# Pacing of the layer 3 row gathers on the Pool DMA queue in attend3

A Trainium2 kernel in raw Bass, reviewed for correctness before it was run.

## The reference

~~~python
import numpy as np
import jax
import jax.numpy as jnp
def _softmax(x, axis=-1):
    return jax.nn.softmax(x, axis=axis)
def _gelu(x):
    return jax.nn.gelu(x, approximate=True)
def _silu(x):
    return jax.nn.silu(x)
def _sigmoid(x):
    return jax.nn.sigmoid(x)
def _layernorm(x, axis=-1, eps=1e-05):
    m = jnp.mean(x, axis=axis, keepdims=True)
    v = jnp.var(x, axis=axis, keepdims=True)
    return (x - m) / jnp.sqrt(v + eps)
def _scatter_add(tgt, idx, src, axis=0):
    return tgt.at[idx].add(src)
def _segment_sum(src, seg, n):
    return jax.ops.segment_sum(src, seg, n)
kernel_name = 'mk_gnn_preln_d4_gnn_r16_9c8155'
def setup_inputs(seed: int=0):
    np.random.seed(seed)
    _w = jnp.asarray
    def _rec_inputs():
        import jax
        import jax.numpy as jnp
        _gk = jax.random.key(seed)
        x = -0.0005121 + 1.001 * jax.random.normal(jax.random.fold_in(_gk, 1), (3125, 64), jnp.float32)
        src = jax.random.randint(jax.random.fold_in(_gk, 2), (100000,), 0, 3125, jnp.int32)
        dst = jax.random.randint(jax.random.fold_in(_gk, 3), (100000,), 0, 3125, jnp.int32)
        _o = jnp.argsort(dst, stable=True)
        src = src[_o]
        dst = dst[_o]
        edge_attr_64 = -8.16379e-05 + 0.999858 * jax.random.normal(jax.random.fold_in(_gk, 12), (100000, 64), jnp.float32)
        return (x, src, dst, edge_attr_64)
    x, src, dst, edge_attr_64 = _rec_inputs()
    def _L0_gnn_setup():
        import jax, jax.numpy as jnp
        import numpy as np
        NEG_SLOPE = 0.2
        def _gat_forward(atom_features, edges, W, a, merge_kernel):
            N = atom_features.shape[0]
            U = W.shape[-1]
            src, dst = (edges[:, 0], edges[:, 1])
            h = jnp.einsum('nf,hfu->nhu', atom_features, W)
            a_src = a[:, :U, 0]
            a_dst = a[:, U:, 0]
            alpha_src = jnp.einsum('nhu,hu->nh', h, a_src)
            alpha_dst = jnp.einsum('nhu,hu->nh', h, a_dst)
            scores = jax.nn.leaky_relu(alpha_src[src] + alpha_dst[dst], NEG_SLOPE)
            att = jnp.exp(jnp.clip(scores, -2.0, 2.0))
            att_sum = jax.ops.segment_sum(att, src, num_segments=N)
            att_norm = att / att_sum[src]
            msgs = h[dst] * att_norm[:, :, None]
            out = jax.ops.segment_sum(msgs, src, num_segments=N)
            merged = out.reshape(N, -1)
            return jax.nn.leaky_relu(merged @ merge_kernel, NEG_SLOPE)
        key = jax.random.key(seed)
        ks = jax.random.split(key, 6)
        N, E, F, U, H = (3125, 50000, 64, 64, 8)
        atom_features = jax.random.normal(ks[0], (N, F), dtype=jnp.float32)
        src = jnp.sort(jax.random.randint(ks[1], (E,), 0, N, dtype=jnp.int32))
        dst = jax.random.randint(ks[2], (E,), 0, N, dtype=jnp.int32)
        edges = jnp.stack([src, dst], axis=1)
        W = jax.random.normal(ks[3], (H, F, U), dtype=jnp.float32) * 0.1
        a = jax.random.normal(ks[4], (H, 2 * U, 1), dtype=jnp.float32) * 0.1
        merge_kernel = jax.random.normal(ks[5], (H * U, U), dtype=jnp.float32) * 0.05
        return {'atom_features': atom_features, 'edges': edges, 'W': W, 'a': a, 'merge_kernel': merge_kernel}
    _L0_gnn_all = _L0_gnn_setup()
    _L0_gnn_in = {k: v for k, v in _L0_gnn_all.items() if k in ('W', 'a', 'merge_kernel')}
    del _L0_gnn_all
    def _L1_gnn_setup():
        import jax, jax.numpy as jnp
        import numpy as np
        N_NODES = 6250
        N_EDGES = 78125
        D_IN = 64
        D_HID = 64
        D_OUT = 64
        def sage_conv(x, edge_index, w_l, b_l, w_r):
            src, dst = (edge_index[0], edge_index[1])
            n = x.shape[0]
            msg_sum = jax.ops.segment_sum(x[src], dst, num_segments=n)
            deg = jax.ops.segment_sum(jnp.ones((src.shape[0],), x.dtype), dst, num_segments=n)
            mean = msg_sum / jnp.maximum(deg, 1.0)[:, None]
            return mean @ w_l + b_l + x @ w_r
        key = jax.random.key(seed)
        ks = jax.random.split(key, 8)
        x = jax.random.normal(ks[0], (N_NODES, D_IN), dtype=jnp.float32)
        edge_index = jax.random.randint(ks[1], (2, N_EDGES), 0, N_NODES, dtype=jnp.int64)
        s1 = 1.0 / np.sqrt(D_IN)
        s2 = 1.0 / np.sqrt(D_HID)
        w1_l = jax.random.uniform(ks[2], (D_IN, D_HID), jnp.float32, -s1, s1)
        w1_r = jax.random.uniform(ks[3], (D_IN, D_HID), jnp.float32, -s1, s1)
        b1 = jax.random.uniform(ks[4], (D_HID,), jnp.float32, -s1, s1)
        w2_l = jax.random.uniform(ks[5], (D_HID, D_OUT), jnp.float32, -s2, s2)
        w2_r = jax.random.uniform(ks[6], (D_HID, D_OUT), jnp.float32, -s2, s2)
        b2 = jax.random.uniform(ks[7], (D_OUT,), jnp.float32, -s2, s2)
        return {'x': x, 'edge_index': edge_index, 'w1_l': w1_l, 'b1': b1, 'w1_r': w1_r, 'w2_l': w2_l, 'b2': b2, 'w2_r': w2_r}
    _L1_gnn_all = _L1_gnn_setup()
    _L1_gnn_in = {k: v for k, v in _L1_gnn_all.items() if k in ('w1_l', 'b1', 'w1_r', 'w2_l', 'b2', 'w2_r')}
    del _L1_gnn_all
    def _L2_gnn_setup():
        import jax, jax.numpy as jnp
        import numpy as np
        N_NODES = 6250
        N_EDGES = 100000
        D_IN = 64
        D_OUT = 64
        key = jax.random.key(seed)
        k_h, k_e, k_src, k_dst, k_w = jax.random.split(key, 5)
        h = jax.random.normal(k_h, (N_NODES, D_IN), dtype=jnp.float32)
        e = jax.random.normal(k_e, (N_EDGES, D_IN), dtype=jnp.float32)
        src = jax.random.randint(k_src, (N_EDGES,), 0, N_NODES, dtype=jnp.int32)
        dst = jax.random.randint(k_dst, (N_EDGES,), 0, N_NODES, dtype=jnp.int32)
        W = jax.random.normal(k_w, (D_OUT, 2 * D_IN), dtype=jnp.float32) * (1.0 / np.sqrt(2 * D_IN))
        b = jnp.zeros((D_OUT,), dtype=jnp.float32)
        return {'h': h, 'e': e, 'src': src, 'dst': dst, 'W': W, 'b': b}
    _L2_gnn_all = _L2_gnn_setup()
    _L2_gnn_in = {k: v for k, v in _L2_gnn_all.items() if k in ('W', 'b')}
    del _L2_gnn_all
    def _L3_gnn_setup():
        import jax, jax.numpy as jnp
        import numpy as np
        N, E, D, H = (3125, 31250, 64, 8)
        LN_EPS = 1e-05
        SM_EPS = 1e-16
        SLOPE = 0.2
        def layer_norm(x, g, b):
            mu = jnp.mean(x, axis=-1, keepdims=True)
            var = jnp.mean((x - mu) ** 2, axis=-1, keepdims=True)
            return (x - mu) * jax.lax.rsqrt(var + LN_EPS) * g + b
        key = jax.random.key(seed)
        ks = jax.random.split(key, 12)
        glorot = lambda k, shape: jax.random.normal(k, shape, jnp.float32) * np.sqrt(2.0 / (shape[0] + shape[-1]))
        return {'x': jax.random.normal(ks[0], (N, D), jnp.float32), 'edge_index': jax.random.randint(ks[1], (2, E), 0, N, jnp.int64), 'W_att': glorot(ks[2], (D, H * D)), 'att_src': glorot(ks[3], (H, D)), 'att_dst': glorot(ks[4], (H, D)), 'bias_att': jnp.zeros((D,), jnp.float32), 'W1': glorot(ks[5], (D, 2 * D)), 'b1': jnp.zeros((2 * D,), jnp.float32), 'W2': glorot(ks[6], (2 * D, D)), 'b2': jnp.zeros((D,), jnp.float32), 'ln1_g': jnp.ones((D,), jnp.float32), 'ln1_b': jnp.zeros((D,), jnp.float32), 'ln2_g': jnp.ones((D,), jnp.float32), 'ln2_b': jnp.zeros((D,), jnp.float32)}
    _L3_gnn_all = _L3_gnn_setup()
    _L3_gnn_in = {k: v for k, v in _L3_gnn_all.items() if k in ('W_att', 'att_src', 'att_dst', 'bias_att', 'W1', 'b1', 'W2', 'b2', 'ln1_g', 'ln1_b', 'ln2_g', 'ln2_b')}
    del _L3_gnn_all
    return {'x': x, 'src': src, 'dst': dst, 'edge_attr_64': edge_attr_64, 'L0_gnn_W': _L0_gnn_in['W'], 'L0_gnn_a': _L0_gnn_in['a'], 'L0_gnn_merge_kernel': _L0_gnn_in['merge_kernel'], 'L1_gnn_w1_l': _L1_gnn_in['w1_l'], 'L1_gnn_b1': _L1_gnn_in['b1'], 'L1_gnn_w1_r': _L1_gnn_in['w1_r'], 'L1_gnn_w2_l': _L1_gnn_in['w2_l'], 'L1_gnn_b2': _L1_gnn_in['b2'], 'L1_gnn_w2_r': _L1_gnn_in['w2_r'], 'L2_gnn_W': _L2_gnn_in['W'], 'L2_gnn_b': _L2_gnn_in['b'], 'L3_gnn_W_att': _L3_gnn_in['W_att'], 'L3_gnn_att_src': _L3_gnn_in['att_src'], 'L3_gnn_att_dst': _L3_gnn_in['att_dst'], 'L3_gnn_bias_att': _L3_gnn_in['bias_att'], 'L3_gnn_W1': _L3_gnn_in['W1'], 'L3_gnn_b1': _L3_gnn_in['b1'], 'L3_gnn_W2': _L3_gnn_in['W2'], 'L3_gnn_b2': _L3_gnn_in['b2'], 'L3_gnn_ln1_g': _L3_gnn_in['ln1_g'], 'L3_gnn_ln1_b': _L3_gnn_in['ln1_b'], 'L3_gnn_ln2_g': _L3_gnn_in['ln2_g'], 'L3_gnn_ln2_b': _L3_gnn_in['ln2_b']}
def reference(x, src, dst, edge_attr_64, L0_gnn_W, L0_gnn_a, L0_gnn_merge_kernel, L1_gnn_w1_l, L1_gnn_b1, L1_gnn_w1_r, L1_gnn_w2_l, L1_gnn_b2, L1_gnn_w2_r, L2_gnn_W, L2_gnn_b, L3_gnn_W_att, L3_gnn_att_src, L3_gnn_att_dst, L3_gnn_bias_att, L3_gnn_W1, L3_gnn_b1, L3_gnn_W2, L3_gnn_b2, L3_gnn_ln1_g, L3_gnn_ln1_b, L3_gnn_ln2_g, L3_gnn_ln2_b):
    import jax
    import jax.numpy as jnp
    def _L0_gnn_ref(atom_features, edges, W, a, merge_kernel):
        import jax, jax.numpy as jnp
        import numpy as np
        NEG_SLOPE = 0.2
        def _gat_forward(atom_features, edges, W, a, merge_kernel):
            N = atom_features.shape[0]
            U = W.shape[-1]
            src, dst = (edges[:, 0], edges[:, 1])
            h = jnp.einsum('nf,hfu->nhu', atom_features, W)
            a_src = a[:, :U, 0]
            a_dst = a[:, U:, 0]
            alpha_src = jnp.einsum('nhu,hu->nh', h, a_src)
            alpha_dst = jnp.einsum('nhu,hu->nh', h, a_dst)
            scores = jax.nn.leaky_relu(alpha_src[src] + alpha_dst[dst], NEG_SLOPE)
            att = jnp.exp(jnp.clip(scores, -2.0, 2.0))
            att_sum = jax.ops.segment_sum(att, src, num_segments=N)
            att_norm = att / att_sum[src]
            msgs = h[dst] * att_norm[:, :, None]
            out = jax.ops.segment_sum(msgs, src, num_segments=N)
            merged = out.reshape(N, -1)
            return jax.nn.leaky_relu(merged @ merge_kernel, NEG_SLOPE)
        return _gat_forward(atom_features, edges, W, a, merge_kernel)
    def _L1_gnn_ref(x, edge_index, w1_l, b1, w1_r, w2_l, b2, w2_r):
        import jax, jax.numpy as jnp
        import numpy as np
        N_NODES = 6250
        N_EDGES = 78125
        D_IN = 64
        D_HID = 64
        D_OUT = 64
        def sage_conv(x, edge_index, w_l, b_l, w_r):
            src, dst = (edge_index[0], edge_index[1])
            n = x.shape[0]
            msg_sum = jax.ops.segment_sum(x[src], dst, num_segments=n)
            deg = jax.ops.segment_sum(jnp.ones((src.shape[0],), x.dtype), dst, num_segments=n)
            mean = msg_sum / jnp.maximum(deg, 1.0)[:, None]
            return mean @ w_l + b_l + x @ w_r
        h = jax.nn.relu(sage_conv(x, edge_index, w1_l, b1, w1_r))
        return sage_conv(h, edge_index, w2_l, b2, w2_r)
    def _L2_gnn_ref(h, e, src, dst, W, b):
        import jax, jax.numpy as jnp
        import numpy as np
        N_NODES = 6250
        N_EDGES = 100000
        D_IN = 64
        D_OUT = 64
        n_nodes = h.shape[0]
        msg = h[src] * e
        summed = jax.ops.segment_sum(msg, dst, num_segments=n_nodes)
        cnt = jax.ops.segment_sum(jnp.ones((msg.shape[0],), msg.dtype), dst, num_segments=n_nodes)
        h_N = summed / jnp.maximum(cnt, 1.0)[:, None]
        h_total = jnp.concatenate([h, h_N], axis=1)
        return h_total @ W.T + b
    def _L3_gnn_ref(x, edge_index, W_att, att_src, att_dst, bias_att, W1, b1, W2, b2, ln1_g, ln1_b, ln2_g, ln2_b):
        import jax, jax.numpy as jnp
        import numpy as np
        N, E, D, H = (3125, 31250, 64, 8)
        LN_EPS = 1e-05
        SM_EPS = 1e-16
        SLOPE = 0.2
        def layer_norm(x, g, b):
            mu = jnp.mean(x, axis=-1, keepdims=True)
            var = jnp.mean((x - mu) ** 2, axis=-1, keepdims=True)
            return (x - mu) * jax.lax.rsqrt(var + LN_EPS) * g + b
        n = x.shape[0]
        h = (x @ W_att).reshape(n, H, D)
        a_src = jnp.einsum('nhc,hc->nh', h, att_src)
        a_dst = jnp.einsum('nhc,hc->nh', h, att_dst)
        loops = jnp.arange(n, dtype=edge_index.dtype)
        src = jnp.concatenate([edge_index[0], loops])
        dst = jnp.concatenate([edge_index[1], loops])
        e = a_src[src] + a_dst[dst]
        e = jnp.where(e > 0, e, SLOPE * e)
        m = jax.ops.segment_max(e, dst, num_segments=n)
        e = jnp.exp(e - m[dst])
        s = jax.ops.segment_sum(e, dst, num_segments=n)
        alpha = e / (s[dst] + SM_EPS)
        msg = alpha[:, :, None] * h[src]
        out = jax.ops.segment_sum(msg, dst, num_segments=n)
        att_out = out.mean(axis=1) + bias_att
        x1 = layer_norm(att_out + x, ln1_g, ln1_b)
        ff = jax.nn.relu(x1 @ W1 + b1) @ W2 + b2
        return layer_norm(ff + x1, ln2_g, ln2_b)
    edge_index = jnp.stack([src, dst])
    edge_index_t = jnp.stack([src, dst], axis=1)
    h = jnp.maximum(_layernorm(x, axis=-1), 0.0)
    x = x + _L0_gnn_ref(h, edge_index_t, L0_gnn_W, L0_gnn_a, L0_gnn_merge_kernel)
    h = jnp.maximum(_layernorm(x, axis=-1), 0.0)
    x = x + _L1_gnn_ref(h, edge_index, L1_gnn_w1_l, L1_gnn_b1, L1_gnn_w1_r, L1_gnn_w2_l, L1_gnn_b2, L1_gnn_w2_r)
    h = jnp.maximum(_layernorm(x, axis=-1), 0.0)
    x = x + _L2_gnn_ref(h, edge_attr_64, src, dst, L2_gnn_W, L2_gnn_b)
    h = jnp.maximum(_layernorm(x, axis=-1), 0.0)
    x = x + _L3_gnn_ref(h, edge_index, L3_gnn_W_att, L3_gnn_att_src, L3_gnn_att_dst, L3_gnn_bias_att, L3_gnn_W1, L3_gnn_b1, L3_gnn_W2, L3_gnn_b2, L3_gnn_ln1_g, L3_gnn_ln1_b, L3_gnn_ln2_g, L3_gnn_ln2_b)
    return x
_drawn_inputs = setup_inputs
def setup_inputs(seed=0):
    import zlib
    import numpy as np
    out = dict(_drawn_inputs(seed))
    spreads = {'L2_gnn_b': (0.0, 0.1),
     'L3_gnn_bias_att': (0.0, 0.1),
     'L3_gnn_b1': (0.0, 0.1),
     'L3_gnn_b2': (0.0, 0.1),
     'L3_gnn_ln1_g': (1.0, 0.2),
     'L3_gnn_ln1_b': (0.0, 0.1),
     'L3_gnn_ln2_g': (1.0, 0.2),
     'L3_gnn_ln2_b': (0.0, 0.1)}
    factors = {'L3_gnn_att_src': 8.0, 'L3_gnn_att_dst': 8.0}
    for name, (base, spread) in spreads.items():
        noise = np.random.default_rng([zlib.crc32(name.encode()), seed]).standard_normal(out[name].shape)
        drawn = base * np.exp(spread * noise) if base else spread * noise
        out[name] = jnp.asarray(drawn.astype(out[name].dtype))
    for name, factor in factors.items():
        out[name] = (out[name] * factor).astype(out[name].dtype)
    return out
~~~

## The kernel before

This version passed the check below.

Parts that the change does not touch are left out, as marked.

~~~python
import math
from contextlib import ExitStack
import concourse.bass as bass
from concourse import mybir
from concourse.bass import OrderedEngineSet
F32 = mybir.dt.float32
BF16 = mybir.dt.bfloat16
F16 = mybir.dt.float16
I32 = mybir.dt.int32
ALU = mybir.AluOpType
ACT = mybir.ActivationFunctionType
AX = mybir.AxisListType
N, E, F, H = 3125, 100000, 64, 8
P = 125
W = N // P
T = 4
U = 8
G = E // (P * T)
ROWS = 100
EACH = E // ROWS
HALVES = EACH // (P * T)
HF = H * F
D = 25
V = N // D
KV = G + V - 1
UV = 12
CW = 26 * D
FAR = 1.0e30
AT_ONCE = 2
HELD = 4
EARLY = 2
EXTRA = 2
WIDE = 112
BATCH = 16
DEEP = 6
TILE = 128
TILES = (E + TILE - 1) // TILE
LAST = E - (TILES - 1) * TILE
TB = (TILES + TILE - 1) // TILE
RING = 12
HOTS = 8
IN_ACC = 8
REST = 2
PACK = 16
BLK = 128
J = 16
NW = W * BLK // J
STEPS3 = TILES + NW - 1
KJ = -(-STEPS3 // PACK) * PACK
STEPS = 4
GROUP = 4
AHEAD = 16
HERE = 16
WEIGHTS = 4
AT_LOAD = 4
SCORED, JOINED, SETTLED = 4, 7, 10
BLOCKS = [(0, 7), (7, 6), (13, 6), (19, 6)]
WIDEST = 7
PAIR = 2
IN_BANK = 4
ZS = 6
RAWS = 4
LOWEST = math.exp(-4.0)
PART = 64
NP = -(-TILES // PART)
RING3 = 320
R3 = F + 1 + H
E_PAD = TILES * TILE
STEPS2 = TILES + W - 1
KT = -(-STEPS2 // PACK) * PACK
class Own:
    def __init__(self, eng, sem):
        self.eng, self.sem, self.n = eng, sem, 0
    def __call__(self, instruction):
        self.n += 1
        instruction.then_inc(self.sem, 1)
        self.eng.wait_ge(self.sem, self.n)
def rounds(nc, eng, step, load, steps, u):
    last = steps // u - 1
    def one_round(q):
        if load:
            values = load(q)
            for j in range(u):
                step(q, j, values[j])
        else:
            for j in range(u):
                step(q, j)
    one_round(0)
    with nc.Fori(1, last, 1, engines=OrderedEngineSet([eng.engine]), hint_back_edge=True) as q:
        one_round(q)
    one_round(last)
def early(q, j, n):
    return isinstance(q, int) and q == 0 and j < n
def over(ap, shape):
    return ap.to_broadcast(list(shape))
class SharedSems:
    def __init__(self, nc, stack, n):
        self.nc, self.used = nc, 0
        self.all = [stack.enter_context(nc.semaphore(f"shared{i}")) for i in range(n)]
        assert [x.num for x in self.all] == list(range(self.all[0].num, self.all[0].num + n))
    def reset(self):
        if self.used:
            first = self.all[0].num
            self.nc.all_engine_barrier(sems_to_clear=range(first, first + self.used))
        self.used = 0
    def take(self):
        self.used += 1
        return self.all[self.used - 1]
class Scope:
    def __init__(self, nc, stack, tag, shared=None):
        self.nc, self.stack, self.tag, self.shared = nc, stack, tag, shared
        if shared:
            shared.reset()
    def sb(self, name, shape, dt=F32):
        return self.stack.enter_context(self.nc.sbuf_tensor(f"{self.tag}_{name}", shape, dt))
    def ps(self, name, shape=(128, 512)):
        return self.stack.enter_context(self.nc.psum_tensor(f"{self.tag}_{name}", list(shape), F32))
    def sem(self, name):
        return self.shared.take()
    def sems(self, name, n):
        return [self.sem(f"{name}{i}") for i in range(n)]
    def pool_dma_sems(self, name, n):
        return [self.stack.enter_context(self.nc.semaphore(f"{self.tag}_{name}{i}")) for i in range(n)]
def keep_windows(v, windows, table):
    each = table.shape[1]
    for i in range(4):
        last = v.tensor_copy(table[32 * i:32 * i + 1, :], windows[32 * i:32 * i + 1, i * each:(i + 1) * each])
    return last
class Unpack:
    def __init__(self, nc, engine, kind, words, count):
        self.nc, self.engine, self.kind, self.words, self.count, self.last = nc, engine, kind, words, count, -1
    def window(self, k):
        assert k == self.last + 1
        self.last = k
        each = self.words.shape[1]
        row, i = 32 * (k // each), k % each
        if i % AT_LOAD == 0:
            _, self.values = self.nc.values_load_multi_w_load_instructions(
                self.words[row:row + 1, i:i + AT_LOAD], engines=[self.kind], min_val=0, max_val=self.count - 1,
                skip_runtime_bounds_check_because="the table holds windows, which are under count")
        return self.values[i % AT_LOAD]
    def place(self, k, window, ring):
        low, high = max(0, k - self.count + 1) // ring, min(k, TILES - 1) // ring
        if low == high:
            place = window * -1 + (k - low * ring)
        else:
            past = self.engine.snap(window * -1 + (k - high * ring))
            place = past + (past < 0) * ring
        return self.engine.snap(place).with_bounds(min_val=0, max_val=ring - 1)
def norm_scratch(s):
    s.mean, s.var, s.root = s.sb("mean", [P, W]), s.sb("var", [P, W]), s.sb("root", [P, W])
    s.cen, s.sq = s.sb("cen", [P, W, F]), s.sb("sq", [P, W, F])
    s.var_ready, s.root_ready, s.norms = s.sem("var_ready"), s.sem("root_ready"), 0
def layer_norm(nc, own, s, x, y, relu=True):
    v = nc.vector
    own(v.tensor_reduce(s.mean[:, :], x, AX.X, ALU.add))
    own(v.tensor_scalar(s.mean[:, :], s.mean[:, :], 1.0 / F, None, ALU.mult))
    own(v.tensor_tensor(s.cen[:, :, :], x, over(s.mean[:, :].unsqueeze(2), (P, W, F)), ALU.subtract))
# ... lines 159 to 174 left out
def set_up(nc, m, io):
    with ExitStack() as stack:
# ... lines 177 to 196 left out
        @block.gpsimd
        def _(pool):
            own = Own(pool, made)
            g = nc.gpsimd
            own(g.memset(m.ident[:, :], 0.0))
# ... lines 202 to 479 left out
def attend(nc, m, tag):
    blocks = [(p, w0, n) for p in range(0, H, PAIR) for w0, n in BLOCKS]
    steps = [(b, w) for b in range(len(blocks)) for w in range(W)]
    with ExitStack() as stack:
# ... lines 484 to 512 left out
        def _(sp):
# ... lines 514 to 531 left out
            for k, (b, w) in enumerate(steps):
                load_raw(k)
                if w == RAWS and b + 1 < len(blocks):
                    load_near(b + 1)
        @block.gpsimd
        def _(pool):
            g = nc.gpsimd
            g.memset(value[:, :, :], 0.0).then_inc(blank, 1)
            pool.wait_ge(blank, 1)
            g.memset(value[F:F + 1, :, F:F + 1], 1.0).then_inc(blank, 1)
            pool.wait_ge(blank, 2)
            def gather(b):
                p, w0, n = blocks[b]
                here = m.gathered[:, w0:w0 + n, :]
                pool.wait_ge(shared, b + 1)
                if p == 0:
                    g.tensor_tensor(here, share[:, 0, 0:n, :], share[:, 1, 0:n, :], ALU.add).then_inc(gathered, 1)
                    return
                g.tensor_tensor(here, here, share[:, 0, 0:n, :], ALU.add).then_inc(kept, 1)
                pool.wait_ge(kept, b - len(BLOCKS) + 1)
                g.tensor_tensor(here, here, share[:, 1, 0:n, :], ALU.add).then_inc(gathered, 1)
            for k, (b, w) in enumerate(steps):
                pool.wait_ge(raw_in[k % RAWS], 32 * (k // RAWS + 1))
                if k >= 2:
                    pool.wait_ge(count_ready, k - 1)
                n = count(k)
                g.tensor_copy(laid[k % 2][:, 0:n * P].rearrange("p (b v d) -> p b v d", b=n, d=D),
                              raw[k % RAWS][:, 0:n * P].rearrange("p (v b d) -> p b v d", b=n, d=D)).then_inc(laid_out, 1)
                if b and w == 5:
                    gather(b - 1)
            gather(len(blocks) - 1)
        @block.vector
        def _(dve):
# ... lines 565 to 603 left out
            for k, (b, w) in enumerate(steps):
                weigh(k)
                if k + 3 < len(steps):
                    add(k + 3)
                if b and w == 4:
                    divide(b - 1)
            divide(len(blocks) - 1)
        @block.scalar
        def _(act):
# ... lines 613 to 638 left out
            for k, (b, w) in enumerate(steps):
                if k + 1 < len(steps):
                    bend(k + 1)
                rise(k)
                if b and w == 0:
                    evict(b - 1)
            evict(len(blocks) - 1)
        @block.tensor
        def _(pe):
# ... lines 648 to 660 left out
            def add_up(k):
                b, w = steps[k]
                n = PAIR * count(k)
                pe.wait_ge(weighed, k + 1)
                if w == 0 and b:
                    pe.wait_ge(evicted, b)
                for c in range(-(-n // IN_BANK)):
# ... lines 668 to 686 left out
            for k, (b, w) in enumerate(steps):
                if k + 1 < len(steps):
                    turn_counts(k + 1)
                add_up(k)
                if b and w == 2:
                    heads(b - 1)
            heads(len(blocks) - 1)
class Counts:
    def __init__(self, nc, stack, m):
# ... lines 696 to 712 left out
        self.counts_in = [stack.enter_context(nc.semaphore(f"counts_in{i}")) for i in range(HELD + EXTRA)]
    def grow(self, nc, stack):
        each = AT_ONCE * V // W * CW
        extra = [stack.enter_context(nc.sbuf_tensor(f"counts_extra{i}", [128, each], F32)) for i in range(EXTRA)]
# ... lines 717 to 729 left out
def count_sum(nc, m, tag, turn_no, with_tiles=False):
# ... lines 731 to 733 left out
    with ExitStack() as stack:
# ... lines 735 to 743 left out
        if tiles:
            @block.gpsimd
            def _(pool):
                tiles.gpsimd(pool)
        @block.sync
        def _(sp):
            room = held.room(turn_no)
            for c, x in enumerate(order):
                if c == HELD and tiles:
                    tiles.sp(sp)
                if c >= room:
                    sp.wait_ge(sums_ready, c - room + 1)
                if x in held.loads and (c >= EARLY if turn_no == 0 else c >= room - 1):
                    held.load(sp, x)
        @block.vector
        def _(dve):
            nc.vector.memset(h_one[:, :, F:F + 1], 1.0)
            nc.vector.tensor_copy(h_one[:, :, 0:F], m.h[:, :, :]).then_inc(h_ready, 1)
            for c, (w, n) in enumerate(chunks):
                if c == 2 and tiles:
                    tiles.find_finish(dve)
                if c == 4 and tiles:
                    tiles.select(dve)
                if c == 6 and tiles:
                    tiles.relate(dve)
                dve.wait_ge(turned, c + 1)
# ... lines 770 to 779 left out
        def _(pe):
# ... lines 781 to 790 left out
            for c, x in enumerate(order):
# ... lines 792 to 801 left out
                if c:
                    turn(c - 1)
                if tiles and c == 3:
                    tiles.count_finished(pe)
                if tiles and c == 5:
                    tiles.pick_keys(pe)
            turn(len(chunks) - 1)
class Tiles:
# ... lines 810 to 822 left out
    def used(self, b):
        return min(TILE, TILES - TILE * b)
    def gpsimd(self, pool):
        g = self.nc.gpsimd
        g.memset(self.src_i[:, :, :], 0).then_inc(self.cleared, 1)
# ... lines 828 to 899 left out
def tile_sum(nc, m, tag, edge_attr):
    rounds_n, batches = -(-STEPS2 // U), (TILES + U - 1) // U
    with ExitStack() as stack:
# ... lines 903 to 936 left out
        @block.gpsimd
        def _(pool):
            nc.gpsimd.memset(zeros[:, :], 0.0).then_inc(zeroed, 1)
            windows3.gpsimd(pool)
            for b in range(batches):
                if b >= RING:
                    pool.wait_ge(sums_ready, finished(b))
                for t in range(tiles_of(b)):
                    k = U * b + t
                    pool.indirect_dma_start(rows[:, b % RING, t, :], None, m.hidden_rows[:, :],
                                            bass.IndirectOffsetOnAxis(ap=m.tile_src[:, k:k + 1], axis=0)
                                            ).then_inc(rows_in[b % RING], 16)
# ... lines 949 to 1117 left out
class Windows3:
# ... lines 1119 to 1141 left out
    def used(self, b):
        return min(TILE, TILES - TILE * b)
    def gpsimd(self, pool):
        g = self.nc.gpsimd
        g.memset(self.dst_i[:, :, :], -1).then_inc(self.cleared, 1)
# ... lines 1147 to 1274 left out
def tables3(nc, m):
    with ExitStack() as stack:
# ... lines 1277 to 1341 left out
            sp.wait_ge(values_ready, 1)
            for lo, hi in ((0, WIDE), (WIDE, P)):
                sp.dma_start(m.node_values[:, :].rearrange("(w p) c -> p w c", p=P)[lo:hi, :, :], m.values3[lo:hi, :, :]).then_inc(written, 16)
            sp.dma_start(m.node_loop[:, :].rearrange("(w p) h -> p w h", p=BLK), loop[:, :, :]).then_inc(written, 16)
            sp.wait_ge(copied, chunks)
            sp.dma_start(m.turned3[:, :], h_turned[:, :]).then_inc(written, 16)
            sp.wait_ge(written, 112)
        @block.gpsimd
        def _(pool):
            pool.wait_ge(values_ready, 1)
            for w in range(W):
                pool.indirect_dma_start(m.firsts[:, :], bass.IndirectOffsetOnAxis(ap=m.first_edge[:, w:w + 1], axis=0),
                                        m.values3[:, w, :], None).then_inc(m.scattered, 16)
def part_tiles(p):
    return min(PART, TILES - PART * p)
def attend3(nc, m):
    groups = -(-STEPS3 // STEPS)
    with ExitStack() as stack:
        s = Scope(nc, stack, "l3", m.shared)
        rows = s.sb("rows", [TILE, RING3, R3])
        att = s.sb("att", [TILE, RING3, H])
        hot = [s.sb(f"hot{i}", [TILE, STEPS, H, J]) for i in range(3)]
        step_att, here = s.sb("step_att", [TILE, AHEAD, STEPS, H]), s.sb("here", [TILE, HERE, J])
        factor = s.sb("factor", [TILE, KJ])
        key_i = [s.sb(f"key_i{i}", [PART, TILE], I32) for i in range(3)]
        key, same, gate = s.sb("key", [PART, TILE]), s.sb("same", [PART, TILE]), s.sb("gate", [PART, H * TILE + 1])
        of_values = m.values3[:, :, :].rearrange("p w c -> p (w c)")
        in_first, in_last = of_values[0:PART, 0:TILE], of_values[0:PART, TILE:2 * TILE]
        raw = s.sb("raw", [PART, TILE, 2 * H])
        z, spare = s.sb("z", [PART, H, TILE]), s.sb("spare", [TILE, H * TILE])
        near = spare[0:PART, :].rearrange("p (h e) -> p h e", h=H)
        loop_in, found = (spare[0:NW // 2, i * 2 * BLK:(i + 1) * 2 * BLK].rearrange("w (a j h) -> w a j h", a=2, h=H)
                          for i in range(2))
        loop_att = spare[0:NW // 2, 4 * BLK:6 * BLK].rearrange("w (a h j) -> w a h j", a=2, h=H)
        top_out = raw[:, 0:TILE // 2, :].rearrange("p e (a h) -> p (e a) h", a=2)
        pack = s.sb("pack", [PART, 4, H])
        first_last = s.sb("first_last", [PART, 2, H])
        last_keys, equal = s.sb("last_keys", [H, PART + 1]), s.sb("equal", [H, 2 * PART + 2])
        ends, ends_max = s.sb("ends", [H, 2 * PART + 1]), s.sb("ends_max", [H, 2 * PART + 1])
        change, shrink = s.sb("change", [H, 1]), s.sb("shrink", [H, 1])
        tile_first = s.sb("tile_first", [PART, NP, 2 * H])
        select = s.sb("select", [H, H, J])
        far_ps = s.ps("far_ps", (128, 2, 512))
        top = far_ps[0:PART, :, :].rearrange("p c (h e) -> p (c h) e", e=TILE)
        att_ps, small_ps = s.ps("att_ps"), s.ps("small_ps")
        sum_ps = [s.ps(f"sum_ps{i}") for i in range(4)]
        own_sem = s.sem("dve_step")
        first_in, firsts_in, found_in = s.pool_dma_sems("pool", 3)
        keys_in, keys_blank, raw_in, loops_in = s.sems("keys_in", 3), s.sem("keys_blank"), s.sem("raw_in"), s.sem("loops_in")
        keyed, top_begun, far_ready, packed = s.sem("keyed"), s.sem("top_begun"), s.sem("far_ready"), s.sem("packed")
        chained, change_ready, shrink_ready, ends_ready = (s.sem(n) for n in ("chained", "change_ready", "shrink_ready", "ends_ready"))
        back, top_ready, top_copied, top_written = (s.sem(n) for n in ("back", "top_ready", "top_copied", "top_written"))
        z_ready, exp_ready, att_turned, att_ready = (s.sem(n) for n in ("z_ready", "exp_ready", "att_turned", "att_ready"))
        hot_ready, sums_ready, acc_ready = (s.sem(n) for n in ("hot_ready", "sums_ready", "acc_ready"))
        here_ready, step_ready = s.sem("here_ready"), s.sem("step_ready")
        less_ready, loop_exp, loop_turned, select_ready = (s.sem(n) for n in ("less_ready", "loop_exp", "loop_turned", "select_ready"))
        rows_in, base = m.rows_in, list(m.rows_base)
        block = stack.enter_context(nc.Block())
        def landed(b):
            return rows_in[b % RING], base[b % RING] + 16 * U * (b // RING) + 16 * min(U, TILES - U * b)
        def key_buffer(p):
            return p % 2 if p + 1 < NP else 2
        def steps_of(g):
            return range(STEPS * g, min(STEPS * g + STEPS, STEPS3))
        def part_groups(p):
            return range(PART * p // STEPS, PART * (p + 1) // STEPS if p + 1 < NP else groups)
        @block.sync
        def _(sp):
            def load_keys(p):
                if p + 1 == NP:
                    sp.wait_ge(keys_blank, 1)
                elif p >= 2:
                    sp.wait_ge(keyed, p - 1)
                n, to = part_tiles(p), key_buffer(p)
                first = PART * TILE * p
                whole = n if p + 1 < NP else n - 1
                sp.dma_start(key_i[to][0:whole, :], m.dst[first:first + whole * TILE].rearrange("(t e) -> t e", e=TILE)
                             ).then_inc(keys_in[to], 16)
                if whole < n:
                    sp.dma_start(key_i[to][whole:n, 0:LAST], m.dst[E - LAST:E].rearrange("(t e) -> t e", t=1)
                                 ).then_inc(keys_in[to], 16)
            def load_raw(p):
                n, first = part_tiles(p), PART * TILE * p
                sp.dma_start(raw[0:n, :, :], m.firsts[first:first + n * TILE, :].rearrange("(t e) c -> t e c", e=TILE)
                             ).then_inc(raw_in, 16)
            load_keys(0)
            load_keys(1)
            sp.wait_ge(m.scattered, 16 * W)
            load_raw(0)
            for p in range(NP):
                if p + 2 < NP:
                    load_keys(p + 2)
                n, first = part_tiles(p), PART * TILE * p
                sp.wait_ge(top_copied, p + 1)
                sp.dma_start(m.reference[first:first + n * TILE, :].rearrange("(t e) h -> t e h", e=TILE), top_out[0:n]
                             ).then_inc(top_written, 16)
                sp.wait_ge(top_written, 16 * (p + 1))
                if p + 1 < NP:
                    load_raw(p + 1)
            sp.dma_start(spare[0:NW // 2, 0:2 * BLK].rearrange("w (a c) -> w a c", a=2),
                         m.node_loop.rearrange("(a w j) h -> w a (j h)", a=2, j=J)).then_inc(loops_in, 16)
        @block.gpsimd
        def _(pool):
            nc.gpsimd.memset(key_i[2][:, :], -1).then_inc(keys_blank, 1)
            def tile_firsts(p, landed):
                n = part_tiles(p)
                pool.indirect_dma_start(tile_first[0:n, p, :], None, m.node_values[:, :],
                                        bass.IndirectOffsetOnAxis(ap=m.first_tile[0:n, p:p + 1], axis=0)).then_inc(landed, 16)
            tile_firsts(0, first_in)
            for t in range(TILES):
                if t == PART:
                    for p in range(1, NP):
                        tile_firsts(p, firsts_in)
                if t >= RING3 and t % 8 == 0:
                    pool.wait_ge(sums_ready, (t + 7 - RING3 + NW - 1) // STEPS + 1)
                if t and t % (REST * U) == 0:
                    pool.wait_ge(*landed(t // U - 1))
                pool.indirect_dma_start(rows[:, t % RING3, :], None, m.table3[:, :],
                                        bass.IndirectOffsetOnAxis(ap=m.tile_src[:, t:t + 1], axis=0)
                                        ).then_inc(rows_in[t // U % RING], 16)
            pool.wait_ge(top_written, 16 * NP)
            for c in range(2 * J):
                pool.indirect_dma_start(found[:, c // J, c % J, :], None, m.reference[:, :],
                                        bass.IndirectOffsetOnAxis(ap=m.found_index[:, c // J, c % J:c % J + 1], axis=0)
                                        ).then_inc(found_in, 16)
        @block.vector
        def _(dve):
            own, v = Own(dve, own_sem), nc.vector
            unpack = Unpack(nc, nc.vector, mybir.EngineType.DVE, m.words3, NW)
            def score(p):
                n = part_tiles(p)
                N_ = slice(0, n)
                dve.wait_ge(keys_in[key_buffer(p)], 16 * (p // 2 + 1) if p + 1 < NP else 32)
                v.tensor_copy(key[N_, :], key_i[key_buffer(p)][N_, :]).then_inc(keyed, 1)
                dve.wait_ge(keyed, p + 1)
                own(v.tensor_tensor(same[N_, 1:TILE], key[N_, 1:TILE], key[N_, 0:TILE - 1], ALU.is_equal))
                own(v.tensor_scalar(gate[N_, 0:H * TILE].rearrange("p (h e) -> p h e", h=H),
                                    over(same[N_, :].unsqueeze(1), (n, H, TILE)), -1.0, FAR, ALU.add, ALU.mult))
                dve.wait_ge(raw_in, 16 * (p + 1))
                if p == 0:
                    dve.wait_ge(first_in, 16)
                elif p == 1:
                    dve.wait_ge(firsts_in, 16 * (NP - 1))
                own(v.tensor_scalar(in_first[N_, :], key[N_, :], key[N_, 0:1], -FAR, ALU.not_equal, ALU.mult))
                own(v.tensor_scalar(in_last[N_, :], key[N_, :], key[N_, TILE - 1:TILE], -FAR, ALU.not_equal, ALU.mult))
                own(v.tensor_copy(raw[N_, 0, 0:H], tile_first[N_, p, 0:H]))
                for h in range(H):
                    last = v.tensor_tensor_scan(near[N_, h, :], same[N_, :], raw[N_, :, h], 0.0, ALU.mult, ALU.add)
                own(last)
                dve.wait_ge(far_ready, p + 1)
                far = far_ps[N_, :, :].rearrange("p c (h e) -> p (c h) e", e=TILE)
                own(v.tensor_tensor(z[N_, :, :], far, near[N_, :, :], ALU.add))
                own(v.scalar_tensor_tensor(z[N_, :, :], z[N_, :, :], 0.2, z[N_, :, :], ALU.mult, ALU.max))
                v.tensor_tensor(top[N_, :, :], z[N_, :, :], raw[N_, :, H:2 * H].rearrange("p e h -> p h e"),
                                ALU.max).then_inc(top_begun, 1)
                dve.wait_ge(top_begun, p + 1)
                flat = far_ps[N_, :, :].rearrange("p c e -> p (c e)")
                own(v.tensor_tensor_scan(flat, gate[N_, 0:H * TILE], flat, -FAR, ALU.add, ALU.max))
                own(v.tensor_tensor_scan(flat[:, ::-1], gate[N_, 1:H * TILE + 1][:, ::-1], flat[:, ::-1], -FAR,
                                         ALU.add, ALU.max))
                v.tensor_copy(pack[N_, 0, :], top[N_, :, 0])
                v.tensor_copy(pack[N_, 1, :], top[N_, :, TILE - 1])
                v.tensor_copy(pack[N_, 2, :], over(key[N_, 0:1], (n, H)))
                v.tensor_copy(pack[N_, 3, :], over(key[N_, TILE - 1:TILE], (n, H))).then_inc(packed, 1)
            def join(p):
                n = part_tiles(p)
                dve.wait_ge(chained, p + 1)
                got = small_ps[0:H, 0:4 * PART].rearrange("p (a t) -> p a t", a=4)
                own(v.tensor_copy(last_keys[:, 1:n + 1], got[:, 3, 0:n]))
                v.tensor_tensor(equal[:, 1:2 * n:2], got[:, 2, 0:n], last_keys[:, 0:n], ALU.is_equal)
                v.tensor_tensor(equal[:, 2:2 * n + 1:2], got[:, 2, 0:n], last_keys[:, 1:n + 1], ALU.is_equal)
                v.tensor_copy(ends[:, 1:2 * n:2], got[:, 0, 0:n])
                own(v.tensor_copy(ends[:, 2:2 * n + 1:2], got[:, 1, 0:n]))
                own(v.tensor_scalar(equal[:, 1:2 * n + 1], equal[:, 1:2 * n + 1], -1.0, FAR, ALU.add, ALU.mult))
                own(v.memset(equal[:, 2 * n + 1:2 * n + 2], -FAR))
                own(v.tensor_tensor_scan(ends_max[:, 0:2 * n + 1], equal[:, 0:2 * n + 1], ends[:, 0:2 * n + 1], -FAR,
                                         ALU.add, ALU.max))
                own(v.tensor_copy(change[:, :], ends[:, 0:1]))
                v.tensor_tensor_scan(ends[:, 0:2 * n + 1][:, ::-1], equal[:, 1:2 * n + 2][:, ::-1],
                                     ends_max[:, 0:2 * n + 1][:, ::-1], -FAR, ALU.add, ALU.max).then_inc(ends_ready, 1)
                dve.wait_ge(ends_ready, p + 1)
                v.tensor_tensor(change[:, :], change[:, :], ends[:, 0:1], ALU.subtract).then_inc(change_ready, 1)
                own(v.tensor_copy(last_keys[:, 0:1], last_keys[:, n:n + 1]))
            def settle(p):
                n = part_tiles(p)
                N_ = slice(0, n)
                dve.wait_ge(back, p + 1)
                own(v.tensor_copy(first_last[N_, :, :], small_ps[N_, 4 * PART:4 * PART + 2 * H].rearrange("p (a h) -> p a h", a=2)))
                own(v.tensor_copy(ends[:, 0:1], ends[:, 2 * n:2 * n + 1]))
                if p:
                    _, values = nc.values_load_multi_w_load_instructions(
                        m.start_step[0:1, p - 1:p], engines=[mybir.EngineType.DVE], min_val=0, max_val=KJ - 1,
                        skip_runtime_bounds_check_because="a tile's last step is under KJ - 1")
                    own(v.scalar_tensor_tensor(factor[:, bass.ds(values[0], 1)], small_ps[:, 4 * PART + 2 * H:4 * PART + 2 * H + 1],
                                               m.mask3[:, p:p + 1], m.unmask3[:, p:p + 1], ALU.mult, ALU.add))
                for a, inside in enumerate((in_first, in_last)):
                    own(v.tensor_tensor(near[N_, :, :], over(inside[N_, :].unsqueeze(1), (n, H, TILE)),
                                        over(first_last[N_, a, :].unsqueeze(2), (n, H, TILE)), ALU.add))
                    last = v.tensor_tensor(top[N_, :, :], near[N_, :, :], top[N_, :, :], ALU.max)
                    if a == 0:
                        own(last)
                last.then_inc(top_ready, 1)
                dve.wait_ge(top_ready, p + 1)
                v.tensor_tensor(z[N_, :, :], z[N_, :, :], top[N_, :, :], ALU.subtract).then_inc(z_ready, 1)
            def build(g):
                if g >= 3:
                    dve.wait_ge(sums_ready, g - 2)
                o, n = STEPS * g % HERE, len(steps_of(g))
                if o == 0:
                    ahead = min(HERE, KJ - STEPS * g)
                    v.tensor_tensor(here[:, 0:ahead, :], over(m.rel3[:, STEPS * g:STEPS * g + ahead].unsqueeze(2), (TILE, ahead, J)),
                                    over(m.window_iota[:, :].unsqueeze(1), (TILE, ahead, J)), ALU.is_equal).then_inc(here_ready, 1)
                    dve.wait_ge(here_ready, STEPS * g // HERE + 1)
                dve.wait_ge(step_ready, g + 1)
                v.tensor_tensor(hot[g % 3][:, 0:n, :, :], over(here[:, o:o + n, :].unsqueeze(2), (TILE, n, H, J)),
                                over(step_att[:, g % AHEAD, 0:n, :].unsqueeze(3), (TILE, n, H, J)), ALU.mult).then_inc(hot_ready, 1)
            def accumulate(g):
                dve.wait_ge(sums_ready, g + 1)
                for k in steps_of(g):
                    i = k - STEPS * g
                    if k:
                        dve.wait_ge(acc_ready, k)
                    window = m.acc[:, bass.ds(unpack.window(k), 1), :].rearrange("p a f -> p (a f)")
                    v.scalar_tensor_tensor(window, window, factor[:, k:k + 1], sum_ps[g % 4][:, i * (F + 1):(i + 1) * (F + 1)],
                                           ALU.mult, ALU.add).then_inc(acc_ready, 1)
            own(v.memset(m.acc[:, :, :], 0.0))
            own(v.memset(factor[:, :], 1.0))
            own(v.memset(same[:, :], 0.0))
            own(v.memset(gate[:, H * TILE:H * TILE + 1], -FAR))
            own(v.memset(equal[:, 0:1], -FAR))
            own(v.memset(ends[:, 0:1], -FAR))
            own(v.memset(last_keys[:, 0:1], -1.0))
# ... lines 1574 to 1577 left out
            for p in range(NP):
                for i, g in enumerate(part_groups(p)):
                    build(g)
                    if g >= 2:
                        accumulate(g - 2)
                    if p + 1 < NP and i == SCORED:
                        score(p + 1)
                    if p + 1 < NP and i == JOINED:
                        join(p + 1)
                    if p + 1 < NP and i == SETTLED:
                        settle(p + 1)
            for g in range(groups - 2, groups):
# ... lines 1590 to 1597 left out
        def _(pe):
            def turn_far(p):
# ... lines 1600 to 1602 left out
                for b in range(PART * p // U, -(-(PART * p + n) // U)):
                    pe.wait_ge(*landed(b))
                for h in range(H):
                    last = nc.tensor.transpose(far_ps[0:n, h // 4, h % 4 * TILE:(h % 4 + 1) * TILE],
# ... lines 1607 to 1648 left out
            for p in range(NP):
                for i, g in enumerate(part_groups(p)):
                    sums(g)
                    if p + 1 < NP and i == SCORED:
                        turn_far(p + 1)
                        chain_ends(p + 1)
                    if p + 1 < NP and i == JOINED:
                        bring_back(p + 1)
                    if p + 1 < NP and i == SETTLED:
                        turn_att(p + 1)
            pe.wait_ge(loop_exp, 1)
# ... lines 1660 to 1692 left out
def finish_layer3(nc, m, io, out):
    with ExitStack() as stack:
# ... lines 1695 to 1733 left out
        def _(dve):
# ... lines 1735 to 1757 left out
            for w in range(W):
# ... lines 1759 to 1764 left out
                v.tensor_tensor(mine[w % 2][:, :].rearrange("f (b h j) -> f b h j", h=H, j=J),
                                weights[w % WEIGHTS][:, :].rearrange("f (b h j) -> f b h j", h=H, j=J),
                                over(own_turned[:, w * P:w * P + BLK].rearrange("f (b j) -> f b j", j=J).unsqueeze(2),
                                     (F, per, H, J)), ALU.mult).then_inc(mine_ready, 1)
                if i == 0 and g >= 2:
                    dve.wait_ge(heads_done, g - 1)
                dve.wait_ge(turned, w + 1)
# ... lines 1772 to 1776 left out
                last.then_inc(heads_ready, 1)
                if i == 0 and g >= 2:
                    add_back(g - 2)
            add_back(groups - 2)
# ... lines 1781 to 1795 left out
        @block.gpsimd
        def _(pool):
            nc.gpsimd.memset(own_turned[:, N:N + BLK - P], 0.0).then_inc(blank, 1)
        @block.tensor
# ... lines 1800 to 1905 left out
def program(nc, io, out):
    m = Memory()
    with ExitStack() as stack:
        def sb(name, shape, dt=F32):
            return stack.enter_context(nc.sbuf_tensor(name, shape, dt))
# ... lines 1911 to 1920 left out
        m.rows_in = [stack.enter_context(nc.semaphore(f"rows_in{i}")) for i in range(RING)]
        m.rows_base = [0] * RING
        m.scattered = stack.enter_context(nc.semaphore("scattered"))
        m.src, m.dst = io["src"], io["dst"]
        def dram(name, shape, dt=F32):
            return nc.dram_tensor(name, shape, dt, kind="Internal").ap()
# ... lines 1927 to 1933 left out
        with ExitStack() as first:
            def first_sb(name, shape, dt=F32):
                return first.enter_context(nc.sbuf_tensor(name, shape, dt))
# ... lines 1937 to 1943 left out
            m.tile_rel = first.enter_context(nc.sbuf_tensor("tile_rel", [TILE, KT], F32))
            m.tile_words = first.enter_context(nc.sbuf_tensor("tile_words", [97, KT // 4], I32))
            with ExitStack() as held:
                m.arena = held.enter_context(nc.sbuf_tensor("arena", [128, HELD * AT_ONCE * V // W * CW], F32))
                m.held = Counts(nc, held, m)
                with ExitStack() as layer0:
                    def layer0_sb(name, shape, dt=F32):
                        return layer0.enter_context(nc.sbuf_tensor(name, shape, dt))
# ... lines 1952 to 1955 left out
                    with ExitStack() as early:
                        def early_sb(name, shape, dt=F32):
                            return early.enter_context(nc.sbuf_tensor(name, shape, dt))
# ... lines 1959 to 1981 left out
        m.acc = stack.enter_context(nc.sbuf_tensor("acc3", [TILE, NW, F + 1], F32))
        attend3(nc, m)
        finish_layer3(nc, m, io, out)
def kernel(**inputs):
# ... lines 1986 to 2009 left out
    for name, value in arrays.items():
        arrays[name] = np.ascontiguousarray(value)
        io[name] = nc.dram_tensor(name + "_in", value.shape, mybir.dt.from_np(value.dtype), kind="ExternalInput").ap()
    out = nc.dram_tensor("out", (N, F), F32, kind="ExternalOutput").ap()
# ... lines 2014 to 2017 left out
~~~

## The change

The layer 3 attention gathers one table row per edge, 128 rows per indirect DMA, into a ring of 320 tiles. The Pool engine used to stop every second batch of eight until the batch just issued had landed, which drained the queue each time. The new version keeps a sliding window: before each batch it waits for the batch six earlier, so up to six batches stay in flight and the queue does not run empty.

~~~diff
--- before.py
+++ after.py
@@ -39,9 +39,9 @@
 TB = (TILES + TILE - 1) // TILE
 RING = 12
 HOTS = 8
 IN_ACC = 8
-REST = 2
+REST = 6
 PACK = 16
 BLK = 128
 J = 16
 NW = W * BLK // J
@@ -1453,10 +1453,10 @@
                     for p in range(1, NP):
                         tile_firsts(p, firsts_in)
                 if t >= RING3 and t % 8 == 0:
                     pool.wait_ge(sums_ready, (t + 7 - RING3 + NW - 1) // STEPS + 1)
-                if t and t % (REST * U) == 0:
-                    pool.wait_ge(*landed(t // U - 1))
+                if t >= REST * U and t % U == 0:
+                    pool.wait_ge(*landed(t // U - REST))
                 pool.indirect_dma_start(rows[:, t % RING3, :], None, m.table3[:, :],
                                         bass.IndirectOffsetOnAxis(ap=m.tile_src[:, t:t + 1], axis=0)
                                         ).then_inc(rows_in[t // U % RING], 16)
             pool.wait_ge(top_written, 16 * NP)
~~~

## The check

The check is the build for the chip, then a run in the instruction-level simulator with its race detector on. The run must end, and the outputs must be finite and agree with the reference within bounds. The ways it can end:

A. it passes
B. a data race: two accesses to the same memory (SBUF, PSUM or DRAM) that nothing orders, a PSUM bank conflict among them
C. a semaphore race: a wait that different increments can meet, or an increment or clear that is not ordered with a wait and can change what the wait sees
D. deadlock or hang: instructions wait on each other for ever, whether the build finds the cycle, the simulator stops, or the run times out
E. NaN or inf turns up in an output or on the way
F. wrong values: finite, but they differ from the reference by more than the check allows
G. a read of memory that was never written or still holds another tile's data, or an access out of bounds
H. the build refuses the kernel: no space, an operand or instruction that the hardware rules do not allow, or a check of the builder such as low-precision accumulation
I. the chip stops the program with an error

## The review, before the run

**Semaphore reuse (the first risk).** Batch b increments `rows_in[b % RING]` with RING = 12, so batches b and b+12 share a semaphore. `landed(b)` asks for the base plus `16 * U * (b // RING) + 16 * min(U, TILES - U * b)`, which is 128 more per full batch. At batch b+6 the Pool now executes `pool.wait_ge(*landed(t // U - REST))`, which is `landed(b)`. Batch b+12 is issued six batches later. No increment of b+12 can therefore help satisfy a wait for b, on Pool or on PE.

The window of 6 is under the ring of 12. The earlier form waited only on odd batches and left the even ones to queue order. The new form waits on every batch from 0 to 91.

**First and last trips.** The first wait is at t = 48, for `landed(0)`, which has been issued. TILES = 782 gives 98 batches, the last with 6 tiles. The last Pool wait is at t = 776, for batch 91, which is a full batch. Batches 92 to 97 get no Pool wait. PE covers them in `turn_far`: part 11 waits for batches 88 to 95, and part 12 for `range(96, 98)`. No gather is left unobserved when the block ends and `rows` is freed.

**Rows ring.** Slot `t % RING3` is reused 320 tiles later. That reuse is ordered by `pool.wait_ge(sums_ready, (t + 7 - RING3 + NW - 1) // STEPS + 1)`, which is unchanged. With NW = 200, t = 320 waits for 52 groups, that is steps 0 to 207. Tile 7 is needed up to step 206 at most. PE waited on the old tile's landing before reading it, so write after write is ordered through PE too. The landing waits removed from Pool were not what protected this buffer.

**Deadlock.** The new waits depend only on DMAs already issued, and those wait on no engine. For the ring wait, `turn_far(5)` follows group 68 and needs tiles up to 383. Tile 376 waits for 66 groups, so there is slack.

**Queue depth.** In-flight gathers rise from about 16 to 48, each with 128 rows. At the start, one `tile_firsts` may precede them, making 49, and at t = 64 the other 12 are issued before the wait for batch 2, making up to 60. `tile_sum` already issues 12 batches of 8, or 96 gathers, before its first ring wait, and that passed. At about 9 descriptors per engine and gather, 60 gathers make at most roughly 540. The Trainium skill's page on debugging hangs names overflow of the Pool descriptor carveout as a hang cause, but this depth is below one the kernel already allows.

**Work that old drains might have ordered by accident.**
- The scatters into `m.firsts` have their own semaphore. SP does `sp.wait_ge(m.scattered, 16 * W)` before `load_raw(0)`.
- DVE overwrites `m.values3` through `in_first` only after `raw_in`, so the scatters' source is safe.
- `tile_firsts` has `first_in` and `firsts_in`, and DVE waits for 16 and 16 * 12.
- The `found` gathers follow `pool.wait_ge(top_written, 16 * NP)`.
- `m.tile_src`, the index table, is not written in any `attend3` code shown.

**Semaphore base.** `base` is copied from `m.rows_base` and the increments per batch are unchanged, so the PE thresholds in `turn_far` stay the right counts.

**Shapes, numerics, uninitialised reads.** No address, layout or arithmetic changes. Every tile is gathered once into the same slot from the same source.

**Least trust.** The deeper Pool queue deserves the least trust, together with the chance that an omitted line uses `REST`. The place of `first_edge` in memory while the scatters drain is also not shown, but the first 16 gathers already ran without a wait before the change.

Chances: A 94%, B 1.5%, C 1.5%, D 1.5%, E 0.2%, F 0.5%, G 0.3%, H 0.3%, I 0.2%.

Forecast: A

## The result

The version passed the check. It also gave the right result on a Trainium2 chip.

## An earlier try

An earlier version of this change failed with a semaphore race:

~~~text
SemaphoreRace: Pool (I-37954) increments semaphore 100:rows_in0 from 1280 to 1296 and is not ordered after PE (I-52422)'s wait for it >= 1280, which can be met by Pool (I-37630) (incremented it to 1168), Pool (I-37633) (incremented it to 1184), Pool (I-37636) (incremented it to 1200), Pool (I-37639) (incremented it to 1216), Pool (I-37642) (incremented it to 1232), Pool (I-37645) (incremented it to 1248), Pool (I-37648) (incremented it to 1264), Pool (I-37651) (incremented it to 1280) and also by Pool (I-37633) (incremented it to 1184), Pool (I-37636) (incremented it to 1200), Pool (I-37639) (incremented it to 1216), Pool (I-37642) (incremented it to 1232), Pool (I-37645) (incremented it to 1248), Pool (I-37648) (incremented it to 1264), Pool (I-37651) (incremented it to 1280) and this update: on hardware the wait may pass after either.
~~~

From that version to this one:

~~~diff
--- before.py
+++ after.py
@@ -34,18 +34,19 @@
 BATCH = 16
 DEEP = 6
 TILE = 128
 TILES = (E + TILE - 1) // TILE
 LAST = E - (TILES - 1) * TILE
 TB = (TILES + TILE - 1) // TILE
 RING = 12
 HOTS = 8
 IN_ACC = 8
+REST = 6
 PACK = 16
 BLK = 128
 J = 16
 NW = W * BLK // J
 STEPS3 = TILES + NW - 1
 KJ = -(-STEPS3 // PACK) * PACK
 STEPS = 4
 GROUP = 4
 AHEAD = 16
@@ -1447,18 +1448,20 @@
                 pool.indirect_dma_start(tile_first[0:n, p, :], None, m.node_values[:, :],
                                         bass.IndirectOffsetOnAxis(ap=m.first_tile[0:n, p:p + 1], axis=0)).then_inc(landed, 16)
             tile_firsts(0, first_in)
             for t in range(TILES):
                 if t == PART:
                     for p in range(1, NP):
                         tile_firsts(p, firsts_in)
                 if t >= RING3 and t % 8 == 0:
                     pool.wait_ge(sums_ready, (t + 7 - RING3 + NW - 1) // STEPS + 1)
+                if t >= REST * U and t % U == 0:
+                    pool.wait_ge(*landed(t // U - REST))
                 pool.indirect_dma_start(rows[:, t % RING3, :], None, m.table3[:, :],
                                         bass.IndirectOffsetOnAxis(ap=m.tile_src[:, t:t + 1], axis=0)
                                         ).then_inc(rows_in[t // U % RING], 16)
             pool.wait_ge(top_written, 16 * NP)
             for c in range(2 * J):
                 pool.indirect_dma_start(found[:, c // J, c % J, :], None, m.reference[:, :],
                                         bass.IndirectOffsetOnAxis(ap=m.found_index[:, c // J, c % J:c % J + 1], axis=0)
                                         ).then_inc(found_in, 16)
         @block.vector
~~~

## Which parts matter

Each of these was run through the same check:

- the change without its part at lines 43 to 43 (from `REST = 2`) of the kernel before: passed the check
- the change without its part at lines 1457 to 1458 (from `if t and t % (REST * U) == 0:`) of the kernel before: passed the check

## Why

**The semaphore ring is shorter than the data ring, and this is the riskiest place.** `rows` holds RING3 = 320 tiles, or 40 batches of U = 8. The landing counts use only RING = 12 semaphores, through `.then_inc(rows_in[t // U % RING], 16)`. Batches 0, 12, 24 and 36 therefore share `rows_in0` before the first consumer wait, which comes at t = 320 (`if t >= RING3 and t % 8 == 0`).

The earlier try had no landing wait on Pool, and it failed here. The message shows the eight gathers of one batch raising the count to 1168 and on to 1280, so they start from 1152. That is nine full batches of 128, as `tile_sum` makes on this semaphore.

The printed instruction numbers step by 3 per gather. From I-37630 to I-37954 is 324, or 108 gathers: tiles 0 to 95 plus the 12 `tile_firsts` issued at t = 64. So the offending increment is the first gather of batch 12, at t = 96. PE's wait for 1280 is `landed(0)`. With batch 12 in flight, seven gathers of batch 0 and one of batch 12 could satisfy it, and PE could read a row tile that had not landed.

**What orders it now.** At t = 48 Pool executes `pool.wait_ge(*landed(t // U - REST))` for batch 0, when only batches 0 to 5 have been issued. Only batch 0's own increments can meet that wait. Batch 12 is issued at t = 96, after it. PE may still execute its wait after batch 12 begins, but the whole of batch 0 is then already in the count. The same holds for every pair b and b+12: the wait for b precedes batch b+6.

**How much of the change is needed.** Neither part is needed alone. With the sliding wait and REST = 2 the check passes. With the old form and REST = 6 it also passes, and there Pool waits only at t = 48, 96, and so on, for batches 5, 11, 17. Batch 0 is then never waited for by name on Pool, and Pool waits for nothing from PE before t = 320.

The same is true of the version before the change, which waited only for odd batches. The race detector therefore appears to accept a landed later gather of the same Pool queue as evidence for the earlier ones. That rule is inferred from these passes; no message states it.

**The slip that would break it.** For the semaphore counts alone, REST could rise to RING: at REST = 12 the wait for batch 0 still comes just before batch 12. At REST = 13 the first wait is at t = 104, after batch 12 has been issued, which would bring back the earlier fault. Neither value was run.

**The rows buffer.** Reuse of a slot is ordered by the unchanged `pool.wait_ge(sums_ready, (t + 7 - RING3 + NW - 1) // STEPS + 1)`. At t = 320 this asks for 52 groups, steps 0 to 207, and tile 7 is last needed at step 206.

**Deadlock.** In Pool's code each gather comes before the landing wait for it. These waits depend on DMAs already issued, so they add no cycle.

**The tail.** The last Pool wait, at t = 776, is for batch 91. PE's loop in `turn_far` waits for batches 92 to 97.

**Not settled.** Whether the sliding form is faster than the old one is not shown by any run. Nor is the greatest number of gathers the Pool queue can hold.

## On a chip

The Trainium skill's page on debugging hangs lists too many descriptors on the Pool queue as a cause of hangs. This version gave the right result on a Trainium2 chip, with a pacing that allows up to 48 row gathers outstanding in `attend3`. The depth reached, a wider window there and the timing are not shown.

## The review in hindsight

The forecast was right. The deciding step was to set the semaphore ring against the wait: "batches b and b+12 share a semaphore" and "At batch b+6 the Pool now executes" the wait for b. That is the hazard that made the earlier try fail, found from the code alone, and the review carried it over to PE's waits as well as Pool's.

The remark that the old form "left the even ones to queue order" also stands. The version before the change and the run with the old form and REST = 6 both pass without a Pool wait on batch 0's semaphore.

Two points could be sharper. "The window of 6 is under the ring of 12" is enough for the semaphore counts but is not their limit: the arithmetic of the counts allows REST up to RING and breaks at REST above it. The review also did not say why `attend3` needs a landing wait on Pool when `tile_sum` shows none in its gather loop. In `tile_sum` the buffer and the semaphores share a ring of 12, so the wait on `sums_ready` before reuse can protect both. In `attend3` the buffer has 40 batches, and that wait comes too late for the semaphores.

## What to carry to other kernels

When DMAs report on a ring of semaphores, compare the ring's length with the number of batches that may be in flight, separately from the length of the data ring. Before a semaphore is used for a new batch, where a wait names the earlier batch's own count, the issuer must know that the earlier batch on it has fully landed; a consumer wait that protects the buffer may come too late for the count. In a change of pacing, find the trip at which the first semaphore is used again and check that a covering wait stands before it. The Trainium skill's page on DMA bandwidth and descriptors reports the same kind of fault as seen on trn2: with two DMAs in flight on one semaphore, a wait passed early and stale data was read.
